# A change to a kernel

A Trainium2 kernel in raw Bass. Each change is traced through the code before it is run; then its result is given, and at the end why.

## The inputs

From the reference program:

~~~python
kernel_name = 'mk_decoder_preln_d1_seqx_r4_3f988f'
~~~

The reference program's inputs, by name, type and shape:

~~~text
x: float32 [4, 512, 512]
ctx_1024: float32 [4, 512, 256]
L0_attn_Wq: float32 [512, 512]
L0_attn_Wk: float32 [512, 512]
L0_attn_Wv: float32 [512, 512]
L0_attn_Wo: float32 [512, 512]
L0_xattn_Wq: float32 [128, 256]
L0_xattn_bq: float32 [128]
L0_xattn_Wk: float32 [128, 256]
L0_xattn_bk: float32 [128]
L0_ffn_gate_W_packed: int32 [4096, 256]
L0_ffn_gate_scales: float32 [4096, 16]
L0_ffn_up_W_packed: int32 [4096, 256]
L0_ffn_up_scales: float32 [4096, 16]
L0_ffn_down_W_packed: int32 [512, 2048]
L0_ffn_down_scales: float32 [512, 128]
~~~

## The kernel

This version passes the check below. Parts that the changes do not touch are left out, as marked.

~~~python
from contextlib import ExitStack
import numpy as np
import concourse.bass as bass
from concourse import mybir
F32 = mybir.dt.float32
F16 = mybir.dt.float16
I32 = mybir.dt.int32
U32 = mybir.dt.uint32
I16 = mybir.dt.int16
U8 = mybir.dt.uint8
ALU = mybir.AluOpType
ACT = mybir.ActivationFunctionType
AX = mybir.AxisListType
RMAX = bass.bass_isa.ReduceOp.max
P = 128
B, T, D = 4, 512, 512
HEADS, DH = 16, 32
C, DX = 256, 128
F = 4096
QBLOCK = 32
TT = T // P
KT = D // P
HG = HEADS // 4
UNITS = HG * TT
NB = F // 256
HALF = 768
EPS = 1e-5
XS = 2.0 ** 11
QS = 2.0 ** -18
AS = 2.0 ** 14
TOP = 127 + 12
CAP = 127 + 60
LUT = 2.0 ** 14
NEG = -3.0e38
WEIGHTS = ("q", "k", "v", "o")
SG, SU, SD = 4, 5, 6
class Steps:
    def __init__(self, eng, sem, base, per):
        self.eng, self.sem, self.base, self.per, self.k = eng, sem, base, per, 0
    def mark(self, ins):
        ins.then_inc(self.sem, 1)
        self.k += 1
    def settle(self):
        self.eng.wait_ge(self.sem, self.base + self.k)
    def end(self):
        assert self.k == self.per, (self.k, self.per)
def decoder_layer(nc, x, ctx_1024, Wq, Wk, Wv, Wo, xWq, xbq, xWk, xbk, gate_p, gate_s, up_p, up_s, down_p, down_s, out):
    with ExitStack() as ctx:
        def sem(name):
            return ctx.enter_context(nc.semaphore(name))
        def psum(name, shape, dt):
            return ctx.enter_context(nc.psum_tensor(name, shape, dt))
        def keep(name, shape, dt):
            return ctx.enter_context(nc.sbuf_tensor(name, shape, dt))
        packed_t = nc.dram_tensor("packed_t", (2 * NB, P, HALF), I16, kind="Internal").ap()
        scale_t = nc.dram_tensor("scale_t", (2 * NB, 8, HALF), F32, kind="Internal").ap()
        qk_dram = nc.dram_tensor("qk_dram", (2, 2, D, T), F16, kind="Internal").ap()
        xf_dram = nc.dram_tensor("xf_dram", (B, P, 2 * KT * T), F16, kind="Internal").ap()
        bank = [psum(f"bank{i}", [P, 512], F32) for i in range(8)]
        X = keep("X", [P, B * TT, D], F32)
# ... lines 61 to 63 left out
        C_EXP, C_NEXP, C_O, C_G, C_I, C_OUT, C_SG, C_SU, C_SD = (col[:, i:i + 1] for i in range(9))
        tmpc = keep("tmpc", [P, 4], F32)
        first = ExitStack()
        def sb(name, shape, dt):
            return first.enter_context(nc.sbuf_tensor(name, shape, dt))
# ... lines 69 to 74 left out
        V = sb("V", [P, TT, D], F32)
        v_tail = sb("v_tail", [P, 2, D], F32)
        prob = sb("prob", [P, 2, 4, T], F32)
        prob_t = sb("prob_t", [P, 2, 4, T], F32)
# ... lines 79 to 87 left out
        o_sum = sb("o_sum", [P, T], F32)
        den = sb("den", [P, 2, 4], F32)
        den_all = sb("den_all", [P, 2, 4], F32)
        r_col = sb("r_col", [P, 2, 4], F32)
        r_den = sb("r_den", [P, 2, P], F32)
        mask = sb("mask", [P, 5 * P], F32)
        ident = sb("ident", [P, P], F32)
# ... lines 95 to 106 left out
        pk_t = sb("pk_t", [P, 2, HALF], I16)
# ... lines 108 to 119 left out
        def sb2(name, shape, dt):
            return second.enter_context(nc.sbuf_tensor(name, shape, dt))
# ... lines 122 to 133 left out
        inter = sb2("inter", [P, 2, T], F32)
        hid = sb2("hid", [P, 2, 2, T], F16)
        second.close()
        ld_w, ld_s, ld_x0, ld_x, ld_small = (sem(n) for n in ("ld_w", "ld_s", "ld_x0", "ld_x", "ld_small"))
# ... lines 138 to 151 left out
        qk_in, t_full = [sem(f"qk_in{i}") for i in range(4)], sem("t_full")
        pt_act, pt_dve, av_done, o_done, o_hi, o_lo = (sem(n) for n in ("pt_act", "pt_dve", "av_done", "o_done", "o_hi", "o_lo"))
        den_done, rcol_done, rden_out = (sem(n) for n in ("den_done", "rcol_done", "rden_out"))
        wo_full, x1_done, mix_full, x2_done = (sem(n) for n in ("wo_full", "x1_done", "mix_full", "x2_done"))
        ct_full, ct_done, qkx_full, qkx_done = (sem(n) for n in ("ct_full", "ct_done", "qkx_full", "qkx_done"))
        en_full, en_max, en_exp, en_step, att_full, att_hi, att_lo = (
            sem(n) for n in ("en_full", "en_max", "en_exp", "en_step", "att_full", "att_hi", "att_lo"))
        pk_conv, pk_full, pk_out0, pk_out1, pk_stored = (sem(n) for n in ("pk_conv", "pk_full", "pk_out0", "pk_out1", "pk_stored"))
        xf_stored = sem("xf_stored")
        in_pk, in_xf = [sem("in_pk0"), sem("in_pk1")], [sem("in_xf0"), sem("in_xf1")]
        dq_step, dq_full, dq_hi, dq_lo = (sem(n) for n in ("dq_step", "dq_full", "dq_hi", "dq_lo"))
        g_full, u_full, g_out, sq_out, cube_out, th_out = (sem(n) for n in ("g_full", "u_full", "g_out", "sq_out", "cube_out", "th_out"))
        gel_out, int_out, hid_hi, hid_lo, down_done, acc_full, acc_out = (
            sem(n) for n in ("gel_out", "int_out", "hid_hi", "hid_lo", "down_done", "acc_full", "acc_out"))
        out_stored, passed = sem("out_stored"), sem("passed")
        LN_PARTS = 2 * TT + 3 + 9 + TT
        ROWS = 4 * UNITS
        wide = [min(T, (i + 2) * P) for i in range(TT)]
        def alone(eng, sem, value):
            eng.wait_ge(sem, value)
            eng.sem_inc(passed, 1)
        def walk(body):
            def run(eng):
                with eng.Fori(0, B - 1) as n:
                    body(n, False)
                body(B - 1, True)
            return run
        block = ctx.enter_context(nc.Block())
        @block.sync
        def _(sp):
            sp.sem_inc(xf_stored, 16)
# ... lines 183 to 194 left out
            def load_ctx(n):
                if not isinstance(n, int) or n > 0:
                    sp.wait_ge(ct_full, n * 2)
                sp.dma_start(c_in[:], ctx_1024[n].rearrange("(t p) c -> p t c", p=P) if isinstance(n, int)
                             else ctx_1024[bass.ds(n, 1)].rearrange("a (t p) c -> p (a t) c", p=P)).then_inc(ld_ctx, 16)
            def stack_heads(n):
                def fetch(g):
                    c, which = g // 2, g % 2
                    sp.wait_ge(qk_in[g % 4], n * 32 + 16 * (g // 4) + 16)
                    for part in range(4):
                        hl = part % 2 if which == 0 else part // 2
                        sp.dma_start(stack[32 * part:32 * part + 32, which, 4 * c:4 * c + 4, :],
                                     qk_dram[which, hl, P * c:P * c + P, :].rearrange("(j d) t -> d j t", d=DH)).then_inc(stacked[g % 4], 16)
                for g in range(2 * HG):
                    c, which = g // 2, g % 2
# ... lines 210 to 215 left out
            for i in range(2):
                sp.wait_ge(st_out, 8 * (i + 1))
                for kk in range(2):
                    hb, piece = (0, kk) if i == 0 else (kk, 2 * (1 - kk))
                    dst = scale_t.rearrange("(n a) k c -> k n a c", a=2)[:, :, hb, 256 * piece:256 * piece + 256]
                    sp.dma_start(dst, gu_st[i][8 * kk:8 * kk + 8, :].rearrange("k (n c) -> k n c", n=NB)).then_inc(st_stored, 16)
            sp.wait_ge(st_out, 17)
            for nb in range(NB):
                sp.dma_start(scale_t[2 * nb + 1, :, 256:768], d_st[8 * nb:8 * nb + 8, :]).then_inc(st_stored, 16)
            stack_heads(0)
            def load_packed(nb):
                for i, src in enumerate((gate_p, up_p)):
                    rows = src.rearrange("(n p r) w -> n p r w", p=P, r=2)
                    sp.dma_start(pk_in[:, 2 * i:2 * i + 2, :], rows[bass.ds(nb, 1)].rearrange("a p r w -> p (a r) w")).then_inc(ld_pk, 16)
                cols = down_p.rearrange("(t p) (n w) -> n p t w", p=P, w=P)
                sp.dma_start(pk_in[:, 4:6, :].rearrange("p a (b w) -> p (a b) w", w=P),
                             cols[bass.ds(nb, 1)].rearrange("a p t w -> p (a t) w")).then_inc(ld_pk, 16)
            def body(n, last):
# ... lines 234 to 237 left out
                for r in range(NB // B):
                    nb = first_nb + r
                    if r + 1 < NB // B:
                        sp.wait_ge(pk_conv, nb + 1)
                        load_packed(nb + 1)
                    sp.wait_ge(pk_out0, nb + 1)
                    sp.dma_start(packed_t[bass.ds(2 * nb, 1)].rearrange("a p c -> p (a c)"), pk_t[:, 0]).then_inc(pk_stored, 16)
                    sp.wait_ge(pk_out1, nb + 1)
                    sp.dma_start(packed_t[bass.ds(2 * nb + 1, 1)].rearrange("a p c -> p (a c)"), pk_t[:, 1]).then_inc(pk_stored, 16)
                sp.wait_ge(pk_stored, 32 * (first_nb + NB // B))
                if not last:
                    stack_heads(n + 1)
# ... lines 250 to 253 left out
            sp.wait_ge(xf_stored, 16 * B + 16)
            sp.wait_ge(pk_stored, 16 * 2 * NB)
            sp.wait_ge(st_stored, 16 * (4 + NB))
            def load_half(hb, slot, ready):
                sp.dma_start(pk_in2[:, slot], packed_t[bass.ds(hb, 1)].rearrange("a p c -> p (a c)")).then_inc(in_pk[ready], 16)
                rows = scale_t[bass.ds(hb, 1)]
                sp.dma_start(sc_in[:, slot], bass.AP(rows.tensor, rows.offset, [[HALF, 8], [0, 16], [1, HALF]])).then_inc(in_pk[ready], 16)
            def load_xf(b, slot, ready):
                sp.dma_start(xf[:, slot].rearrange("p a k t -> p (a k t)"),
                             xf_dram[bass.ds(b, 1)].rearrange("a p c -> p (a c)")).then_inc(in_xf[ready], 16)
# ... lines 264 to 268 left out
            def mlp_loads(i2, odd, dequant, nxt):
                it = 2 * i2 + odd
                if dequant:
                    sp.wait_ge(dq_full, it + 3)
                    load_half(it + 4, odd, odd)
                if nxt:
                    if not isinstance(it, int) or it > 0:
                        sp.wait_ge(down_done, 4 * it - 1 + 1)
                    load_xf((it + 1) % B, 1 - odd, 1 - odd)
            def store(it):
                sp.wait_ge(acc_out, it + 1)
                sp.dma_start(out[it % B].rearrange("(t p) d -> p t d", p=P), X[:, (it % B) * TT:(it % B + 1) * TT, :]).then_inc(out_stored, 16)
# ... lines 281 to 292 left out
        def _(pool):
# ... lines 294 to 303 left out
            def value_sums(n):
                pool.wait_ge(v_out, n * TT + TT)
                nc.gpsimd.tensor_tensor(v_tail[:, 1], V[:, 2], V[:, 3], ALU.add).then_inc(vt_step, 1)
                pool.wait_ge(vt_step, n * 2 + 1)
                nc.gpsimd.tensor_tensor(v_tail[:, 0], v_tail[:, 1], V[:, 1], ALU.add).then_inc(vt_step, 1)
            pool.wait_ge(st_stored, 16 * (4 + NB))
            value_sums(0)
            def body(n, last):
                for r in range(NB // B):
                    nb = n * (NB // B) + r
                    if r > 0:
                        pool.wait_ge(pk_full, 2 * nb)
                    alone(pool, ld_pk, (nb + 1) * 48)
                    nc.gpsimd.tensor_copy(pk_16[:].rearrange("p a w -> p (a w)"),
                                          pk_in[:].rearrange("p a w -> p (a w)").bitcast(U8)
                                          .rearrange("p (c four) -> p c four", four=4)[:, :, 0]).then_inc(pk_conv, 1)
                if not last:
                    value_sums(n + 1)
            walk(body)(pool)
        @block.tensor
        def _(pe):
            def three(o, lhs, rhs, first, stop):
                pe.matmul(o, lhs(0), rhs(0), start=first, stop=False)
                pe.matmul(o, lhs(0), rhs(1), start=False, stop=False)
                return pe.matmul(o, lhs(1), rhs(0), start=False, stop=stop)
            def spread(st, n, banks):
                for k in range(KT):
                    for t in range(TT):
                        if st < 2:
                            src = xn[:, t, P * k:P * k + P]
                        else:
                            src = xn[:, t, 256 * (k // 2) + k % 2:256 * (k // 2) + 256:2]
                        mm = pe.transpose(bank[banks + k][:, P * t:P * t + P], src, ident[:])
                    mm.then_inc(spread_full[st], 1)
            def qkv(n, groups):
                for g in groups:
                    bk = bank[g % 4]
                    if g == 0:
                        pe.wait_ge(spread_lo[0], n * KT + KT)
                    if g >= 4:
                        pe.wait_ge(qk_lo, n * 8 + min(g - 3, 8))
                    for k in range(KT):
                        if g < 8:
                            w, c = g % 2, g // 2
                            mm = three(bk[:], lambda a: w_split[:, a, w, k, P * c:P * c + P], lambda a: xt[:, a, k, :], k == 0, k == KT - 1)
                        else:
                            t = g - 8
                            mm = three(bk[:], lambda a: xt[:, a, k, P * t:P * t + P], lambda a: w_split[:, a, 2, k, :], k == 0, k == KT - 1)
                    mm.then_inc(qkv_full, 1)
            def scores(n, u, j):
                hg, i = u // TT, u % TT
                if i == 0 and j == 0:
                    for g in (2 * hg, 2 * hg + 1):
                        pe.wait_ge(stacked[g % 4], n * 128 + 64 * (g // 4) + 64)
                if u > 0:
                    pe.wait_ge(exp_done, n * ROWS + 4 * (u - 1) + j + 1)
                h = 4 * hg + j
                pe.matmul(bank[j][:, 0:wide[i]], stack[:, 0, h, P * i:P * i + P], stack[:, 1, h, 0:wide[i]],
                          start=True, stop=True).then_inc(s_full, 1)
            def turn(n, u, j):
                i = u % TT
                pe.wait_ge(exp_done, n * ROWS + 4 * u + j + 1)
                if u == 0 and j == 0:
                    pe.wait_ge(att_lo, n * KT + KT)
                if j >= 2:
                    pe.wait_ge(pt_act, n * 3 * UNITS + 3 * u + j - 1)
                elif u > 0:
                    if j == 0:
                        pe.wait_ge(pt_act, n * 3 * UNITS + 3 * u)
                    else:
                        pe.wait_ge(pt_dve, n * UNITS + u)
                    if i == 0:
                        pe.wait_ge((pk_out0, pk_out1)[j], n * (NB // B) + u // TT)
                for k in range(wide[i] // P):
                    mm = pe.transpose(bank[4 + j % 2][:, P * k:P * k + P], prob[:, u % 2, j, P * k:P * k + P], ident[:])
                mm.then_inc(t_full, 1)
            def values(n, u):
                hg, i = u // TT, u % TT
                pe.wait_ge(pt_act, n * 3 * UNITS + 3 * u + 3)
                pe.wait_ge(pt_dve, n * UNITS + u + 1)
                if u == 0:
                    pe.wait_ge(vt_step, n * 2 + 2)
                if u >= 2:
                    pe.wait_ge(o_done, n * UNITS + u - 1)
                blocks = wide[i] // P
                out_bank = bank[6 + u % 2]
                for k in range(blocks):
                    beyond = k == blocks - 1 and i < TT - 1
                    v = v_tail[:, i, :] if beyond and i < 2 else V[:, k, :]
                    for j in range(4):
                        h = 4 * hg + j
                        pe.matmul(out_bank[32 * j:32 * j + 32, 0:P], v[:, DH * h:DH * h + DH],
                                  prob_t[:, u % 2, j, P * k:P * k + P], start=(k == 0), stop=(k == blocks - 1))
                pe.wait_ge(rcol_done, n * UNITS + u + 1)
                for j in range(4):
                    mm = pe.matmul(out_bank[32 * j:32 * j + 32, P:2 * P], r_col[:, u % 2, j:j + 1].to_broadcast([P, DH]), ident[:], start=True, stop=True)
                mm.then_inc(av_done, 1)
            def out_proj(n):
                pe.wait_ge(o_lo, n * HG + HG)
                pe.wait_ge(pk_out0, (n + 1) * (NB // B))
                pe.wait_ge(pk_out1, (n + 1) * (NB // B))
                for t in range(TT):
                    for k in range(KT):
                        mm = three(bank[4 + t][:], lambda a: o_t[:, a, k, P * t:P * t + P], lambda a: w_split[:, a, 3, k, :], k == 0, k == KT - 1)
                    mm.then_inc(wo_full, 1)
            def mix(n):
                pe.wait_ge(spread_lo[1], n * KT + KT)
                pe.wait_ge(att_lo, n * KT + KT)
                for t in range(TT):
                    for k in range(KT):
                        mm = three(bank[4 + t][:], lambda a: o_t[:, a, k, P * t:P * t + P], lambda a: att_t[:, a, k, :], k == 0, k == KT - 1)
                    mm.then_inc(mix_full, 1)
            def context_in(n):
                pe.wait_ge(ld_ctx, n * 16 + 16)
                for cc in range(2):
                    for t in range(TT):
                        mm = pe.transpose(bank[4 + cc][:, P * t:P * t + P], c_in[:, t, P * cc:P * cc + P], ident[:])
                    mm.then_inc(ct_full, 1)
            def context_qk(n):
                pe.wait_ge(ct_done, n * 2 + 2)
                for i in range(2):
                    for cc in range(2):
                        mm = pe.matmul(bank[6 + i][:], xw_t[:, cc, i, :], c_t[:, cc, :], start=(cc == 0), stop=(cc == 1))
                    mm.then_inc(qkx_full, 1)
            def energies(n):
                pe.wait_ge(qkx_done, n * 2 + 2)
                for m in range(TT):
                    pe.matmul(bank[4 + m][:], qk_x[:, 0, P * m:P * m + P], qk_x[:, 1, :], start=True, stop=True).then_inc(en_full, 1)
            def context_out(n):
                pe.wait_ge(en_step, n * 5 + 5)
                for k in range(KT):
                    for m in range(TT):
                        mm = pe.transpose(bank[4 + k][:, P * m:P * m + P], e_p[:, m, P * k:P * k + P], ident[:])
                    mm.then_inc(att_full, 1)
            def repack(n, r):
                nb = n * (NB // B) + r
                pe.wait_ge(pk_conv, nb + 1)
                for half in range(2):
                    if half == 0:
                        pe.wait_ge(pt_act, n * 3 * UNITS + 3 * (TT * r + 3) + 3)
                    else:
                        pe.wait_ge(pt_dve, n * UNITS + TT * r + 4)
                    bk = bank[4 + half][:].bitcast(F16)
                    tiles = [[(0, 0), (1, 0)], [(0, 1), (1, 1)], [(2, 0), (3, 0)]] if half == 0 else \
                            [[(2, 1), (3, 1)], [(4, 0), (4, 1)], [(5, 0), (5, 1)]]
                    for q in range(3):
                        for e, (a, w) in enumerate(tiles[q]):
                            mm = pe.transpose(bk[:, 256 * q + P * e:256 * q + P * e + P], pk_16[:, a, P * w:P * w + P], ident16[:])
                    mm.then_inc(pk_full, 1)
            pe.wait_ge(const_done, 3)
            pe.wait_ge(ld_s, 48)
            for i in range(2):
                for q in range(8):
                    if i > 0:
                        pe.wait_ge(st_out, q + 1)
                    for e in range(4):
                        mm = pe.transpose(bank[q][0:16, P * e:P * e + P], gs_in[:, i, 4 * q + e, :], ident[:])
                    mm.then_inc(st_full, 1)
            pe.wait_ge(st_out, 9)
            for t in range(KT):
                mm = pe.transpose(bank[0][:, P * t:P * t + P], ds_in[:, t, :], ident[:])
            mm.then_inc(st_full, 1)
            pe.wait_ge(ld_small, 64)
            pe.wait_ge(st_out, 10)
            for cc in range(2):
                for i in range(2):
                    mm = pe.transpose(bank[1][:, 256 * cc + P * i:256 * cc + P * i + P], xw[:, i, P * cc:P * cc + P], ident[:])
            mm.then_inc(xw_full, 1)
            pe.wait_ge(st_out, 17)
# ... lines 473 to 507 left out
                if nxt:
                    context_out(n + 1)
            between(-1, False, True)
            def body(n, last):
                pe.wait_ge(v_out, n * TT + TT)
                for j in range(4):
                    scores(n, 0, j)
                for u in range(UNITS):
                    for j in range(4):
                        if u + 1 < UNITS:
                            scores(n, u + 1, j)
                        turn(n, u, j)
                        if j == 2 and u > 0:
                            values(n, u - 1)
                    if u % TT == TT - 1:
                        repack(n, u // TT)
                values(n, UNITS - 1)
                if not last:
                    pe.wait_ge(ln_done[0], (n + 2) * TT)
                    pe.wait_ge(exp_done, (n + 1) * ROWS)
                    spread(0, n + 1, 0)
                between(n, True, not last)
                if last:
                    pe.wait_ge(spread_lo[2], B * KT)
            walk(body)(pe)
            def gate_up(it, par, s):
# ... lines 534 to 539 left out
                for which in range(2):
                    done = (g_full, u_full)[which]
                    bk = bank[2 * (s % 2) + which]
                    if not (isinstance(it, int) and it == 0 and s < 2):
                        pe.wait_ge((sq_out, int_out)[which], 4 * it + s - 1)
                    for k in range(KT):
                        kk, nib = k // 2, k % 2
                        if which == 0:
                            off, at = 0, 256 * kk
                        else:
                            off, at = (0, 512) if kk == 0 else (1, 0)
                        slot = g4 + 2 * nbl + off
                        def w(a):
                            if isinstance(slot, int):
                                return ring[:, a, slot, nib, at + P * r:at + P * r + P]
                            return ring[:, a, bass.ds(slot, 1), nib, at + P * r:at + P * r + P].rearrange("p a c -> p (a c)")
                        mm = three(bk[:], w, lambda a: xf[:, par, a, k, :], k == 0, k == KT - 1)
                    mm.then_inc(done, 1)
            def down(it, par, s):
# ... lines 559 to 564 left out
                def w(a):
                    if isinstance(slot, int):
                        return ring[:, a, slot, r, 256:768]
                    return ring[:, a, bass.ds(slot, 1), r, 256:768].rearrange("p a c -> p (a c)")
# ... lines 569 to 571 left out
            def iteration(it, par, nxt):
                for s in range(4):
                    if s < 3:
                        gate_up(it, par, s + 1)
                    elif nxt:
                        gate_up(it + 1, 1 - par, 0)
                    down(it, par, s)
# ... lines 579 to 587 left out
        def _(act):
            def spread_heads(st, n, banks):
                dst = xt if st == 0 else o_t
                for k in range(KT):
                    act.wait_ge(spread_full[st], n * KT + k + 1)
                    nc.scalar.activation(dst[:, 0, k, :], bank[banks + k][:], ACT.Copy, scale=XS).then_inc(spread_hi[st], 1)
            def qkv_heads(n, groups):
                for g in groups:
                    act.wait_ge(qkv_full, n * 12 + g + 1)
                    if g < 8:
                        if g >= 4:
                            act.wait_ge(qk_in[g % 4], n * 32 + 16)
                        elif not isinstance(n, int) or n > 0:
                            act.wait_ge(qk_in[g % 4], n * 32)
                        nc.scalar.activation(qk[:, g % 4, 0, :], bank[g % 4][:], ACT.Copy, scale=QS).then_inc(qk_hi, 1)
                    else:
                        nc.scalar.copy(V[:, g - 8, :], bank[g % 4][:]).then_inc(v_out, 1)
            def exp(n, u, j):
                i = u % TT
                act.wait_ge(shift_done, n * ROWS + 4 * u + j + 1)
                if u >= 2:
                    act.wait_ge(t_full, n * ROWS + 4 * (u - 2) + j + 1)
                nc.scalar.activation(prob[:, u % 2, j, 0:wide[i]], bank[j][:, 0:wide[i]], ACT.Exp,
                                     bias=nmx[:, u % 2, j:j + 1], accum_out=den[:, u % 2, j:j + 1]).then_inc(exp_done, 1)
            def turned(n, u, j):
                i = u % TT
                act.wait_ge(t_full, n * ROWS + 4 * u + j + 1)
                if u >= 2:
                    act.wait_ge(av_done, n * UNITS + u - 1)
                nc.scalar.copy(prob_t[:, u % 2, j, 0:wide[i]], bank[4 + j % 2][:, 0:wide[i]]).then_inc(pt_act, 1)
            def recip_out(n, u):
                act.wait_ge(av_done, n * UNITS + u + 1)
                nc.scalar.copy(r_den[:, u % 2, :], bank[6 + u % 2][:, P:2 * P]).then_inc(rden_out, 1)
            def out_head(n, hg):
                act.wait_ge(o_done, n * UNITS + 4 * hg + 4)
                if hg == 0:
                    act.wait_ge(xf_stored, n * 16 + 16)
                nc.scalar.copy(o_t[:, 0, hg, :], o_sum[:]).then_inc(o_hi, 1)
            def repacked(n, r):
                nb = n * (NB // B) + r
                act.wait_ge(pk_full, 2 * nb + 1)
                if r > 0:
                    act.wait_ge(pk_stored, 32 * nb)
                nc.scalar.copy(pk_t[:, 0], bank[4][:].bitcast(F16)[:, 0:HALF]).then_inc(pk_out0, 1)
            def context_in(n):
                for cc in range(2):
                    act.wait_ge(ct_full, n * 2 + cc + 1)
                    nc.scalar.copy(c_t[:, cc, :], bank[4 + cc][:]).then_inc(ct_done, 1)
            def context_qk(n):
                for i in range(2):
                    act.wait_ge(qkx_full, n * 2 + i + 1)
                    nc.scalar.activation(qk_x[:, i, :], bank[6 + i][:], ACT.Identity, bias=xb[:, i:i + 1]).then_inc(qkx_done, 1)
            def energy_exp(n):
                for m in range(TT):
                    act.wait_ge(en_max, n * TT + m + 1)
                    nc.scalar.activation(e_p[:, m, :], bank[4 + m][:], ACT.Exp, bias=x_nm[:, m:m + 1],
                                         accum_out=x_den[:, m:m + 1]).then_inc(en_exp, 1)
            def context_heads(n):
                for k in range(KT):
                    act.wait_ge(att_full, n * KT + k + 1)
                    nc.scalar.copy(att_t[:, 0, k, :], bank[4 + k][:]).then_inc(att_hi, 1)
            def between(n, prev, nxt):
                if nxt:
# ... lines 651 to 676 left out
            act.wait_ge(xw_full, 1)
            nc.scalar.copy(xw_t[:].rearrange("p a b c -> p (a b c)"), bank[1][:]).then_inc(xw_done, 1)
            spread_heads(0, 0, 0)
            act.wait_ge(ld_small, 64)
            act.wait_ge(st_stored, 16 * (4 + NB))
            between(-1, False, True)
            def body(n, last):
                act.wait_ge(att_full, n * KT + KT)
                for u in range(UNITS):
                    for j in range(4):
                        exp(n, u, j)
                        if j >= 2:
                            turned(n, u, j - 2)
                        elif j == 0 and u > 0:
                            turned(n, u - 1, 2)
                        if j == 1 and u % TT == 0 and u > 0:
                            repacked(n, u // TT - 1)
                        if j == 1 and u >= 2:
                            recip_out(n, u - 2)
                        if j == 0 and u % TT == 2 and u > TT:
                            out_head(n, u // TT - 1)
                turned(n, UNITS - 1, 2)
                repacked(n, HG - 1)
                recip_out(n, UNITS - 2)
                recip_out(n, UNITS - 1)
                out_head(n, HG - 1)
                if not last:
                    spread_heads(0, n + 1, 0)
                between(n, True, not last)
            walk(body)(act)
            act.wait_ge(xf_stored, 16 * B + 16)
            act.wait_ge(pk_stored, 16 * 2 * NB)
            def dequant(hb, slot):
                act.wait_ge(dq_full, hb + 1)
                nc.scalar.copy(ring[:, 0, slot] if isinstance(slot, int) else ring[:, 0, bass.ds(slot, 1)].rearrange("p a b c -> p (a b) c"),
                               w_full[:]).then_inc(dq_hi, 1)
            def gate(it, s):
                q = s % 2
                step = 4 * it + s
                early = isinstance(it, int) and it == 0 and s < 2
                act.wait_ge(g_full, step + 1)
                if not early:
# ... lines 719 to 726 left out
                if not early:
                    act.wait_ge(down_done, step - 1)
                nc.scalar.copy(hid[:, q, 0], inter[:, q]).then_inc(hid_hi, 1)
            def iteration(it, deq, nxt):
                for s in range(4):
                    if s < 3:
                        gate(it, s + 1)
                    elif nxt:
                        gate(it + 1, 0)
                    if s == 0 and deq:
                        if not isinstance(it, int) or it > 0:
                            act.wait_ge(down_done, 4 * it)
                        dequant(it + 4, (it + 4) % 8)
# ... lines 740 to 749 left out
        def _(dve):
            def norm_part(st, n, part):
                tile = lambda t: X[:, t, :] if isinstance(t, int) else X[:, bass.ds(t, 1), :].rearrange("p a d -> p (a d)")
                t = part % TT
                if part >= TT:
                    alone(dve, ln_step[st], n * (LN_PARTS - TT) + min(part, LN_PARTS - TT))
                if part < TT:
                    ins = nc.vector.bn_stats(st6[:, t, :], tile(n * TT + t))
                elif part < 2 * TT:
                    ins = nc.vector.bn_aggr(mv[:, t, :], st6[:, t, :])
                elif part == 2 * TT:
                    ins = nc.vector.tensor_scalar(var[:], mv[:, :, 1], EPS, None, ALU.add)
                elif part == 2 * TT + 1:
                    ins = nc.vector.tensor_scalar(rsi[:], var[:].bitcast(I32), 1, None, ALU.logical_shift_right)
                elif part == 2 * TT + 2:
                    ins = nc.vector.tensor_scalar(rs[:, 0].bitcast(I32), rsi[:], -1.0, float(0x5F3759DF), ALU.mult, ALU.add)
                elif part < LN_PARTS - TT:
                    newton = (part - 2 * TT) % 3
                    if newton == 0:
                        ins = nc.vector.tensor_tensor(rs[:, 1], rs[:, 0], rs[:, 0], ALU.mult)
                    elif newton == 1:
                        ins = nc.vector.scalar_tensor_tensor(rs[:, 1], rs[:, 1], -0.5, var[:], ALU.mult, ALU.mult)
                    else:
                        ins = nc.vector.scalar_tensor_tensor(rs[:, 0], rs[:, 1], 1.5, rs[:, 0], ALU.add, ALU.mult)
                else:
                    t = part - (LN_PARTS - TT)
                    nc.vector.tensor_scalar(xn[:, t, :], tile(n * TT + t), mv[:, t, 0:1], rs[:, 0, t:t + 1],
                                            ALU.subtract, ALU.mult).then_inc(ln_done[st], 1)
                    return
                ins.then_inc(ln_step[st], 1)
            def norm(st, n):
                for part in range(LN_PARTS):
                    norm_part(st, n, part)
            def spread_tails(st, n, banks):
                dst = xt if st == 0 else o_t
                for k in range(KT):
                    dve.wait_ge(spread_hi[st], n * KT + k + 1)
                    nc.vector.scalar_tensor_tensor(dst[:, 1, k, :], bank[banks + k][:], XS, dst[:, 0, k, :],
                                                   ALU.mult, ALU.subtract).then_inc(spread_lo[st], 1)
            def qkv_tails(n, groups):
                for g in groups:
                    dve.wait_ge(qk_hi, n * 8 + g + 1)
                    nc.vector.scalar_tensor_tensor(qk[:, g % 4, 1, :], bank[g % 4][:], QS, qk[:, g % 4, 0, :],
                                                   ALU.mult, ALU.subtract).then_inc(qk_lo, 1)
            def row_max(n, u, j):
                i = u % TT
                alone(dve, s_full, n * ROWS + 4 * u + j + 1)
                nc.vector.tensor_tensor_reduce(out=bank[j][:, 0:wide[i]], in0=bank[j][:, 0:wide[i]],
                                               in1=mask[:, P * (3 - i):P * (3 - i) + wide[i]], scale=C_EXP,
                                               scalar=0.0 if i < TT - 1 else NEG, op0=ALU.mult, op1=ALU.max,
                                               accum_out=mx[:, u % 2, j:j + 1]).then_inc(max_done, 1)
            def shift(n, u, j):
                dve.wait_ge(max_done, n * ROWS + 4 * u + j + 1)
                nc.vector.tensor_scalar(nmx[:, u % 2, j:j + 1], mx[:, u % 2, j:j + 1], -1.0, None, ALU.mult).then_inc(shift_done, 1)
            def turned(n, u):
                i = u % TT
                dve.wait_ge(t_full, n * ROWS + 4 * u + 4)
                if u >= 2:
                    dve.wait_ge(av_done, n * UNITS + u - 1)
                nc.vector.tensor_copy(prob_t[:, u % 2, 3, 0:wide[i]], bank[5][:, 0:wide[i]]).then_inc(pt_dve, 1)
            def all_tokens(n, u):
                i = u % TT
                dve.wait_ge(exp_done, n * ROWS + 4 * u + 4)
                ins = nc.vector.scalar_tensor_tensor(den_all[:, u % 2, :], prob[:, u % 2, :, wide[i] - 1], float(T - wide[i]), den[:, u % 2, :],
                                                     ALU.mult, ALU.add)
                ins.then_inc(den_done, 1)
            def reciprocals(n, u):
                dve.wait_ge(den_done, n * UNITS + u + 1)
                nc.vector.reciprocal(r_col[:, u % 2, :], den_all[:, u % 2, :]).then_inc(rcol_done, 1)
            def divide(n, u):
                hg, i = u // TT, u % TT
                if i == 0 and hg > 0:
                    dve.wait_ge(o_hi, n * HG + hg)
                    dve.wait_ge(o_lo, n * HG + hg)
                dve.wait_ge(rden_out, n * UNITS + u + 1)
                nc.vector.scalar_tensor_tensor(o_sum[:, P * i:P * i + P], bank[6 + u % 2][:, 0:P], QS, r_den[:, u % 2, :],
                                               ALU.mult, ALU.mult).then_inc(o_done, 1)
            def out_tail(n, hg):
                dve.wait_ge(o_hi, n * HG + hg + 1)
                nc.vector.tensor_tensor(o_t[:, 1, hg, :], o_sum[:], o_t[:, 0, hg, :], ALU.subtract).then_inc(o_lo, 1)
            def repacked(n, r):
                nb = n * (NB // B) + r
                dve.wait_ge(pk_full, 2 * nb + 2)
                if r > 0:
                    dve.wait_ge(pk_stored, 32 * nb)
                nc.vector.tensor_copy(pk_t[:, 1], bank[5][:].bitcast(F16)[:, 0:HALF]).then_inc(pk_out1, 1)
            def residual(n, full, banks, factor, done):
                for t in range(TT):
                    dve.wait_ge(full, n * TT + t + 1)
                    at = n * TT + t
                    xv = X[:, at, :] if isinstance(at, int) else X[:, bass.ds(at, 1), :].rearrange("p a d -> p (a d)")
                    nc.vector.scalar_tensor_tensor(xv, bank[banks + t][:], factor, xv, ALU.mult, ALU.add).then_inc(done, 1)
                alone(dve, done, n * TT + TT)
            def context(n):
                for m in range(TT):
                    dve.wait_ge(en_full, n * TT + m + 1)
                    nc.vector.tensor_reduce(x_nm[:, m:m + 1], bank[4 + m][:], AX.X, ALU.max, negate=True).then_inc(en_max, 1)
                dve.wait_ge(en_exp, n * TT + TT)
                nc.vector.reciprocal(x_rden[:], x_den[:]).then_inc(en_step, 1)
                dve.wait_ge(en_step, n * 5 + 1)
                for m in range(TT):
                    nc.vector.tensor_scalar(e_p[:, m, :], e_p[:, m, :], x_rden[:, m:m + 1], AS, ALU.mult, ALU.mult).then_inc(en_step, 1)
            def context_tails(n):
                for k in range(KT):
                    dve.wait_ge(att_hi, n * KT + k + 1)
                    nc.vector.tensor_tensor(att_t[:, 1, k, :], bank[4 + k][:], att_t[:, 0, k, :], ALU.subtract).then_inc(att_lo, 1)
# ... lines 856 to 903 left out
            def pair(dst, a, s, b):
                steps.mark(nc.vector.scalar_tensor_tensor(dst, a, s, b, ALU.mult, ALU.mult))
            def one(dst, a, s):
                steps.mark(nc.vector.tensor_scalar(dst, a, s, None, ALU.mult))
# ... lines 908 to 923 left out
                dve.wait_ge(w_hi, w + 1)
                nc.vector.scalar_tensor_tensor(w_split[:, 1, w], w_raw[:, w], fac[:, w:w + 1], w_split[:, 0, w],
                                               ALU.mult, ALU.subtract).then_inc(w_lo, 1)
            spread_tails(0, 0, 0)
            dve.wait_ge(w_lo, 4)
            between(-1, False, True)
            dve.wait_ge(const_done, 3)
            dve.wait_ge(ld_x, 16 * (B - 1))
            def body(n, last):
                for u in range(UNITS):
                    for j in range(4):
                        row_max(n, u, j)
                        if j == 0 and u > 0:
                            all_tokens(n, u - 1)
                        if j == 1 and u > 0:
                            turned(n, u - 1)
                        if j == 2 and u > 0:
                            reciprocals(n, u - 1)
                        if j == 3 and u >= 2:
                            divide(n, u - 2)
                        shift(n, u, j)
                        if j == 1 and u % TT == 0 and u > 0:
                            repacked(n, u // TT - 1)
                        if j == 2 and u % TT == 2 and u > TT:
                            out_tail(n, u // TT - 1)
                        part = (4 * u + j) // 2 - 2
                        if not last and j % 2 == 0 and 0 <= part < LN_PARTS:
                            norm_part(0, n + 1, part)
                all_tokens(n, UNITS - 1)
                turned(n, UNITS - 1)
                reciprocals(n, UNITS - 1)
                repacked(n, HG - 1)
                divide(n, UNITS - 2)
                divide(n, UNITS - 1)
                out_tail(n, HG - 1)
                if not last:
                    spread_tails(0, n + 1, 0)
                between(n, True, not last)
            walk(body)(dve)
            dve.wait_ge(xf_stored, 16 * B + 16)
            dve.wait_ge(pk_stored, 16 * 2 * NB)
            def dequant(hb, slot, par):
                steps = Steps(dve, dq_step, hb * 6, 6)
                dve.wait_ge(in_pk[par], 32 * (hb // 2) + 32)
                words = pk_in2[:, par].bitcast(U32)
# ... lines 969 to 980 left out
                sc = sc_in[:, par]
                nc.vector.tensor_tensor(w_full[:], codes[:].rearrange("p a c -> p (a c)").bitcast(F16).rearrange("p (a c) -> p a c", a=2),
                                        sc.unsqueeze(1).to_broadcast([P, 2, HALF]), ALU.mult).then_inc(dq_full, 1)
                dve.wait_ge(dq_hi, hb + 1)
                lo, hi = (ring[:, a, slot] if isinstance(slot, int) else ring[:, a, bass.ds(slot, 1)].rearrange("p a b c -> p (a b) c") for a in (1, 0))
                nc.vector.tensor_tensor(lo, w_full[:], hi, ALU.subtract).then_inc(dq_lo, 1)
            def gate(it, s):
                q = s % 2
                step = 4 * it + s
                early = isinstance(it, int) and it == 0 and s < 2
                dve.wait_ge(sq_out, step + 1)
                if not early:
# ... lines 993 to 1001 left out
            def add_out(it):
                dve.wait_ge(down_done, 4 * it + 4)
                for t in range(TT):
                    at = (it % B) * TT + t
                    xv = X[:, at, :] if isinstance(at, int) else X[:, bass.ds(at, 1), :].rearrange("p a d -> p (a d)")
                    ins = nc.vector.scalar_tensor_tensor(xv, bank[4 + t][:], C_OUT, xv, ALU.mult, ALU.add)
                ins.then_inc(acc_out, 1)
            def iteration(it, par, deq, nxt):
                for s in range(4):
                    if s < 3:
                        gate(it, s + 1)
                    elif nxt:
                        gate(it + 1, 0)
                    if s == 0 and deq:
                        dequant(it + 4, (it + 4) % 8, par)
                add_out(it)
# ... lines 1018 to 1028 left out
FAC_STEPS = 6 + 10
GELU_A = 0.7978845608028654
GELU_B = 0.044715
_INS = ["x", "ctx_1024", "L0_attn_Wq", "L0_attn_Wk", "L0_attn_Wv", "L0_attn_Wo", "L0_xattn_Wq", "L0_xattn_bq",
        "L0_xattn_Wk", "L0_xattn_bk", "L0_ffn_gate_W_packed", "L0_ffn_gate_scales", "L0_ffn_up_W_packed",
        "L0_ffn_up_scales", "L0_ffn_down_W_packed", "L0_ffn_down_scales"]
_OUTS = [((4, 512, 512), "float32")]
def kernel(**inputs):
# ... lines 1037 to 1042 left out
    for name in _INS:
        a = _np.ascontiguousarray(inputs[name])
        arrays[f"in_{name}_dram"] = a
        args.append(nc.dram_tensor(f"in_{name}_dram", a.shape, _mybir.dt.from_np(a.dtype), kind="ExternalInput").ap())
    for i, (shape, dtype) in enumerate(_OUTS):
        dt = _mybir.dt.from_np(_np.dtype(dtype))
        args.append(nc.dram_tensor(f"out_{i}_dram", shape, dt, kind="ExternalOutput").ap())
# ... lines 1050 to 1054 left out
~~~

## The check

Each version is built for the chip and then run in the instruction-level simulator with its race detector on. The run must end, and the outputs must be finite and agree with the reference within bounds. A version can fail by a data race, a semaphore race, a deadlock, NaN or inf, wrong values, a read of memory that it has not written, or a refusal by the build. The simulator fills memory that was never written with NaN and refuses most reads of bytes that still belong to an earlier tile.

## Change 1, to the kernel above

~~~diff
--- before.py
+++ after.py
@@ -167,6 +167,18 @@
         LN_PARTS = 2 * TT + 3 + 9 + TT
         ROWS = 4 * UNITS
         wide = [min(T, (i + 2) * P) for i in range(TT)]
+        def turn_slot(h):
+            return h + 2 * (h // 16)
+        def pack_slot(r, half):
+            return 18 * r + 16 + half
+        def turn_bank(slot):
+            return bank[(4, 5, 7)[slot % 3]]
+        def turn_read(n, slot):
+            r, h = slot // 18, slot % 18
+            if h >= 16:
+                return (pk_out0, pk_out1)[h - 16], n * (NB // B) + r + 1
+            u, j = (16 * r + h) // 4, h % 4
+            return (pt_act, n * 3 * UNITS + 3 * u + j + 1) if j < 3 else (pt_dve, n * UNITS + u + 1)
         def alone(eng, sem, value):
             eng.wait_ge(sem, value)
             eng.sem_inc(passed, 1)
@@ -361,21 +373,14 @@
                 pe.matmul(bank[j][:, 0:wide[i]], stack[:, 0, h, P * i:P * i + P], stack[:, 1, h, 0:wide[i]],
                           start=True, stop=True).then_inc(s_full, 1)
             def turn(n, u, j):
-                i = u % TT
+                i, slot = u % TT, turn_slot(4 * u + j)
                 pe.wait_ge(exp_done, n * ROWS + 4 * u + j + 1)
-                if u == 0 and j == 0:
+                if slot == 0:
                     pe.wait_ge(att_lo, n * KT + KT)
-                if j >= 2:
-                    pe.wait_ge(pt_act, n * 3 * UNITS + 3 * u + j - 1)
-                elif u > 0:
-                    if j == 0:
-                        pe.wait_ge(pt_act, n * 3 * UNITS + 3 * u)
-                    else:
-                        pe.wait_ge(pt_dve, n * UNITS + u)
-                    if i == 0:
-                        pe.wait_ge((pk_out0, pk_out1)[j], n * (NB // B) + u // TT)
+                if slot >= 3:
+                    pe.wait_ge(*turn_read(n, slot - 3))
                 for k in range(wide[i] // P):
-                    mm = pe.transpose(bank[4 + j % 2][:, P * k:P * k + P], prob[:, u % 2, j, P * k:P * k + P], ident[:])
+                    mm = pe.transpose(turn_bank(slot)[:, P * k:P * k + P], prob[:, u % 2, j, P * k:P * k + P], ident[:])
                 mm.then_inc(t_full, 1)
             def values(n, u):
                 hg, i = u // TT, u % TT
@@ -386,17 +391,17 @@
                 if u >= 2:
                     pe.wait_ge(o_done, n * UNITS + u - 1)
                 blocks = wide[i] // P
-                out_bank = bank[6 + u % 2]
+                at = 2 * P * (u % 2)
                 for k in range(blocks):
                     beyond = k == blocks - 1 and i < TT - 1
                     v = v_tail[:, i, :] if beyond and i < 2 else V[:, k, :]
                     for j in range(4):
                         h = 4 * hg + j
-                        pe.matmul(out_bank[32 * j:32 * j + 32, 0:P], v[:, DH * h:DH * h + DH],
+                        pe.matmul(bank[6][32 * j:32 * j + 32, at:at + P], v[:, DH * h:DH * h + DH],
                                   prob_t[:, u % 2, j, P * k:P * k + P], start=(k == 0), stop=(k == blocks - 1))
                 pe.wait_ge(rcol_done, n * UNITS + u + 1)
                 for j in range(4):
-                    mm = pe.matmul(out_bank[32 * j:32 * j + 32, P:2 * P], r_col[:, u % 2, j:j + 1].to_broadcast([P, DH]), ident[:], start=True, stop=True)
+                    mm = pe.matmul(bank[6][32 * j:32 * j + 32, at + P:at + 2 * P], r_col[:, u % 2, j:j + 1].to_broadcast([P, DH]), ident[:], start=True, stop=True)
                 mm.then_inc(av_done, 1)
             def out_proj(n):
                 pe.wait_ge(o_lo, n * HG + HG)
@@ -439,11 +444,8 @@
                 nb = n * (NB // B) + r
                 pe.wait_ge(pk_conv, nb + 1)
                 for half in range(2):
-                    if half == 0:
-                        pe.wait_ge(pt_act, n * 3 * UNITS + 3 * (TT * r + 3) + 3)
-                    else:
-                        pe.wait_ge(pt_dve, n * UNITS + TT * r + 4)
-                    bk = bank[4 + half][:].bitcast(F16)
+                    pe.wait_ge(*turn_read(n, pack_slot(r, half) - 3))
+                    bk = turn_bank(pack_slot(r, half))[:].bitcast(F16)
                     tiles = [[(0, 0), (1, 0)], [(0, 1), (1, 1)], [(2, 0), (3, 0)]] if half == 0 else \
                             [[(2, 1), (3, 1)], [(4, 0), (4, 1)], [(5, 0), (5, 1)]]
                     for q in range(3):
@@ -517,7 +519,7 @@
                         if u + 1 < UNITS:
                             scores(n, u + 1, j)
                         turn(n, u, j)
-                        if j == 2 and u > 0:
+                        if j == 3 and u > 0:
                             values(n, u - 1)
                     if u % TT == TT - 1:
                         repack(n, u // TT)
@@ -614,10 +616,10 @@
                 act.wait_ge(t_full, n * ROWS + 4 * u + j + 1)
                 if u >= 2:
                     act.wait_ge(av_done, n * UNITS + u - 1)
-                nc.scalar.copy(prob_t[:, u % 2, j, 0:wide[i]], bank[4 + j % 2][:, 0:wide[i]]).then_inc(pt_act, 1)
+                nc.scalar.copy(prob_t[:, u % 2, j, 0:wide[i]], turn_bank(turn_slot(4 * u + j))[:, 0:wide[i]]).then_inc(pt_act, 1)
             def recip_out(n, u):
                 act.wait_ge(av_done, n * UNITS + u + 1)
-                nc.scalar.copy(r_den[:, u % 2, :], bank[6 + u % 2][:, P:2 * P]).then_inc(rden_out, 1)
+                nc.scalar.copy(r_den[:, u % 2, :], bank[6][:, 2 * P * (u % 2) + P:2 * P * (u % 2) + 2 * P]).then_inc(rden_out, 1)
             def out_head(n, hg):
                 act.wait_ge(o_done, n * UNITS + 4 * hg + 4)
                 if hg == 0:
@@ -628,7 +630,7 @@
                 act.wait_ge(pk_full, 2 * nb + 1)
                 if r > 0:
                     act.wait_ge(pk_stored, 32 * nb)
-                nc.scalar.copy(pk_t[:, 0], bank[4][:].bitcast(F16)[:, 0:HALF]).then_inc(pk_out0, 1)
+                nc.scalar.copy(pk_t[:, 0], turn_bank(pack_slot(r, 0))[:].bitcast(F16)[:, 0:HALF]).then_inc(pk_out0, 1)
             def context_in(n):
                 for cc in range(2):
                     act.wait_ge(ct_full, n * 2 + cc + 1)
@@ -693,7 +695,7 @@
                             repacked(n, u // TT - 1)
                         if j == 1 and u >= 2:
                             recip_out(n, u - 2)
-                        if j == 0 and u % TT == 2 and u > TT:
+                        if j == 1 and u % TT == 2 and u > TT:
                             out_head(n, u // TT - 1)
                 turned(n, UNITS - 1, 2)
                 repacked(n, HG - 1)
@@ -806,7 +808,7 @@
                 dve.wait_ge(t_full, n * ROWS + 4 * u + 4)
                 if u >= 2:
                     dve.wait_ge(av_done, n * UNITS + u - 1)
-                nc.vector.tensor_copy(prob_t[:, u % 2, 3, 0:wide[i]], bank[5][:, 0:wide[i]]).then_inc(pt_dve, 1)
+                nc.vector.tensor_copy(prob_t[:, u % 2, 3, 0:wide[i]], turn_bank(turn_slot(4 * u + 3))[:, 0:wide[i]]).then_inc(pt_dve, 1)
             def all_tokens(n, u):
                 i = u % TT
                 dve.wait_ge(exp_done, n * ROWS + 4 * u + 4)
@@ -822,7 +824,7 @@
                     dve.wait_ge(o_hi, n * HG + hg)
                     dve.wait_ge(o_lo, n * HG + hg)
                 dve.wait_ge(rden_out, n * UNITS + u + 1)
-                nc.vector.scalar_tensor_tensor(o_sum[:, P * i:P * i + P], bank[6 + u % 2][:, 0:P], QS, r_den[:, u % 2, :],
+                nc.vector.scalar_tensor_tensor(o_sum[:, P * i:P * i + P], bank[6][:, 2 * P * (u % 2):2 * P * (u % 2) + P], QS, r_den[:, u % 2, :],
                                                ALU.mult, ALU.mult).then_inc(o_done, 1)
             def out_tail(n, hg):
                 dve.wait_ge(o_hi, n * HG + hg + 1)
@@ -832,7 +834,7 @@
                 dve.wait_ge(pk_full, 2 * nb + 2)
                 if r > 0:
                     dve.wait_ge(pk_stored, 32 * nb)
-                nc.vector.tensor_copy(pk_t[:, 1], bank[5][:].bitcast(F16)[:, 0:HALF]).then_inc(pk_out1, 1)
+                nc.vector.tensor_copy(pk_t[:, 1], turn_bank(pack_slot(r, 1))[:].bitcast(F16)[:, 0:HALF]).then_inc(pk_out1, 1)
             def residual(n, full, banks, factor, done):
                 for t in range(TT):
                     dve.wait_ge(full, n * TT + t + 1)
@@ -933,16 +935,16 @@
                 for u in range(UNITS):
                     for j in range(4):
                         row_max(n, u, j)
-                        if j == 0 and u > 0:
+                        if j == 0 and u >= 3:
+                            divide(n, u - 3)
+                        if j == 1 and u > 0:
                             all_tokens(n, u - 1)
-                        if j == 1 and u > 0:
+                        if j == 2 and u > 0:
                             turned(n, u - 1)
-                        if j == 2 and u > 0:
+                        if j == 3 and u > 0:
                             reciprocals(n, u - 1)
-                        if j == 3 and u >= 2:
-                            divide(n, u - 2)
                         shift(n, u, j)
-                        if j == 1 and u % TT == 0 and u > 0:
+                        if j == 2 and u % TT == 0 and u > 0:
                             repacked(n, u // TT - 1)
                         if j == 2 and u % TT == 2 and u > TT:
                             out_tail(n, u // TT - 1)
@@ -953,6 +955,7 @@
                 turned(n, UNITS - 1)
                 reciprocals(n, UNITS - 1)
                 repacked(n, HG - 1)
+                divide(n, UNITS - 3)
                 divide(n, UNITS - 2)
                 divide(n, UNITS - 1)
                 out_tail(n, HG - 1)
~~~

### Trace

1. The hunks, in order:
 - New helpers `turn_slot`, `pack_slot`, `turn_bank`, `turn_read` map transposes and packs onto banks 4, 5, 7.
 - `turn` takes its bank from the slot and waits on the reader of slot-3.
 - `values` writes only bank 6, at columns `at = 2*P*(u%2)`.
 - `repack` uses the slot banks and waits on slot-3.
 - PE `body` moves `values(u-1)` from j==2 to j==3.
 - ACT `turned`, `recip_out` and `repacked` read the new banks, and `out_head` moves to j==1.
 - DVE `turned`, `divide` and `repacked` read the new banks.
 - DVE `body` puts `divide(u-3)` at j==0, `all_tokens` at 1, `turned` at 2, `reciprocals` at 3, `repacked` at 2. The tail gains `divide(UNITS-3)`.

2. Slot arithmetic. Each group has 16 turns and 2 packs, so 18 slots.
 - h=15 gives slot 15, bank 4. The packs take 16 (bank 5) and 17 (bank 7), and h=16 gives slot 18, bank 4. Slot 71 is the last pack, bank 7.
 - `turn_read(n,15)` gives u=3, j=3, so `pt_dve >= 16n+4`. `turn_read(n,16)` gives `pk_out0 >= 4n+1`. `turn_read(n,14)` gives `pt_act >= 48n+12`.
 - Each is exactly the count after that reader, so reuse of banks 4, 5 and 7 is ordered.

3. Do slots 1 and 2 touch a bank still held by the context work? Slot 0 waits `att_lo >= n*KT+KT`, and slots 1 and 2 follow on PE. `context_tails` reads banks 4 to 7 before those increments. Bank 7 is covered with bank 5.

4. Does a moved wait close a cycle?
 - Take the group edge, u=4. `repack(0)` half 1 waits `turned(3,2)`, which ACT issues after `exp(4,0)`. That needs `shift(4,0)`, after DVE `divide(1)`.
 - `divide(1)` needs `recip_out(1)` at ACT u=3, j=1, which needs `values(1)`, issued at PE u=2, j=3. All of that precedes.
 - `turn(4,0)` waits DVE `turned(3)` at (4,2), which needs only scores already issued. `turn(4,2)` waits `pk_out1` at DVE (4,2), also before `shift(4,3)`.
 - `out_head(0)` at ACT (6,1) needs `o_done` 4, from `divide(3)` at DVE (6,0). `out_tail(0)` at (6,2) follows. `divide(4)` at (7,0) waits counts 1 and 1, both produced.
 - The tail's `divide(13)` supplies the 14 that `values(15)` awaits. No cycle appears.

5. Operands reused after the moves.
 - `all_tokens(u-1)` at (u,1) reads `prob[(u-1)%2]` and `den`. Their overwrite by `exp(u+1,0)` waits `shift(u+1,0)`, later on DVE.
 - `r_den[u%2]` is rewritten by `recip_out(u+2)`, which waits `values(u+2)`, which waits `o_done >= u+1`, meaning `divide(u)` is complete. Both close.

6. Accumulation in the shared bank 6. `start=True` for the other half clears the has_written bits of bank and quadrant, not data (the Trainium skill, PSUM page). Each unit's sums finish before the denominator matmuls start, and the next unit's start comes later on PE. No open group loses its bits.

7. Bank 6 across engines: formerly consecutive units had separate banks, 6 and 7. The PSUM page says TensorE writes and VectorE or ScalarE accesses of the same bank and quadrant collide even at disjoint columns. So must every read of unit u-1 be ordered with `values(u)`?
 - ACT, in the loop: `recip_out(u-1)` is at ACT (u+1,1). PE issues `values(u)` after `turn(u+1,3)`, which waits `exp_done` for `exp(u+1,3)`. ScalarE is strict FIFO by that page, and that exp comes after `recip_out(u-1)`. The move to j==3 closes this pair.

8. DVE, in the loop: `divide(u-1)` is now at DVE (u+2,0). Take u=1: `values(1)` on PE at (2,3), `divide(0)` on DVE at (3,0).
 - `values(1)` waits `exp_done` 12 through `turn(2,3)`, `pt_act` 6, `pt_dve` 2, and `rcol_done` 2 midway. `o_done` is not awaited since u<2. The latest DVE event among these is `shift(2,3)`, feeding `exp(2,3)`. `divide(0)` lies after it.
 - `divide(0)` follows `row_max(3,0)`, which waits `s_full` 13, from `scores(3,0)` at PE (2,0), before `values(1)`. It also waits `rden_out` 1, from `recip_out(0)` at ACT (2,1). Neither implies `values(1)` finished.
 - So PE writes bank 6 columns 256:512 on all four quadrants while DVE may read columns 0:128 of bank 6, with no edge in either direction.

9. Middle trip, u=8: `values(8)` waits `o_done >= 16n+7`, i.e. `divide(6)`. `divide(7)` at DVE (10,0) waits `rden_out` 16n+8 and `scores(10,0)` from PE (9,0). `values(8)` sits at PE (9,3). Again no edge. DVE needs only one `row_max` after `shift(9,3)`, while PE needs `exp(9,3)` plus four transposes, so the spans lie close and overlap is plausible.

10. Last trip: `values(15)` follows `repack(n,3)` and waits `pt_act` 48, `pt_dve` 16, `o_done` 14 and `rcol_done` 16. ACT's tail runs `turned(15,2)`, `repacked(3)`, then `recip_out(14)`, waiting only `av_done` 15. `repacked(3)` waits the first pack half, issued before `values(15)`. So ACT's read of bank 6 columns 128:256 is unordered with PE's writes to 256:512. `divide(14)` has the same gap. Here step 7's closing exp does not exist.

11. The other readers: `out_proj` writes banks 4 to 7 after `o_lo` 4, `pk_out0` and `pk_out1`, which cover bank 6's last divide and bank 7's last pack. The left-out lines of `between` run outside these loops and cannot add an edge inside them.

12. Weighing: slots, counts, data bytes and progress hold. The missing order is on bank 6, first between `values(1)` and `divide(0)`, and repeated in later units and in the tail. Columns are disjoint, so values would stay right if overlap were tolerated, but a bank conflict is a race under the check. The forecast is a bank race between PE and DVE on bank 6.

Verdict before the run: it fails with a data race (chance of passing: 12 in 100).

### Result

The version failed with a data race.

~~~text
PsumBankConflict: PSUM bank conflict (core 0): PE WRITE(bank6) and the earlier DVE READ(bank6) both use PSUM bank 6, partitions 0-31, and nothing orders them: the earlier instruction is DVE instruction #125 and engine PE is only synchronized with DVE instructions through #122.
Prior Instruction I-7098 : DVE TensorScalarPtr wait:S[rden_out]>=R[DVE_tmp_7032] out=[dt.float32@o_sum_set:[[512, 128], [1, 128]]] in=[dt.float32@bank6_set:[[512, 128], [1, 128]], 0.000003814697265625, dt.float32@r_den_set:[[256, 128], [1, 128]]] op0=AluOpType.mult reverse0=False op1=AluOpType.mult reverse1=False apply_transpose=False is_tensor_scalar_addr=False is_scalar_tensor_tensor=True is_tensor_tensor_scan=False negate_second_output=False  update:S[o_done]++1
Current Instruction I-1069 :  PE Matmult wait:S[pt_dve]>=R[PE_tmp_1048] out=[dt.float32@bank6_set+256:[[512, 32], [1, 128]]] in=[dt.float32@prob_t_set+2048:[[4096, 128], [1, 128]], dt.float32@V_set:[[2048, 128], [1, 32]]] start_tensor_calc=True stop_tensor_calc=False tile_size=(128, 32) tile_position=(0, 0) 
~~~

## Trying a fix

Step 8 found it: `bank6_set+256` is `values(1)` and the earlier DVE read is `divide(0)`; PE is synchronized through #122, not #125. `values(u)` must await `divide(u-1)`, which also covers `recip_out(u-1)` and step 10's tail. There `divide(13)` must precede `repacked`, avoiding deadlock.

~~~diff
--- before.py
+++ after.py
@@ -389,6 +389,6 @@
                 if u == 0:
                     pe.wait_ge(vt_step, n * 2 + 2)
-                if u >= 2:
-                    pe.wait_ge(o_done, n * UNITS + u - 1)
+                if u >= 1:
+                    pe.wait_ge(o_done, n * UNITS + u)
                 blocks = wide[i] // P
                 at = 2 * P * (u % 2)
@@ -955,6 +955,6 @@
                 turned(n, UNITS - 1)
                 reciprocals(n, UNITS - 1)
+                divide(n, UNITS - 3)
                 repacked(n, HG - 1)
-                divide(n, UNITS - 3)
                 divide(n, UNITS - 2)
                 divide(n, UNITS - 1)
~~~

Each `values(u)` now starts after both readers of unit u-1, because `divide(u-1)` itself waits for `recip_out(u-1)`. The risk is a deadlock. In the loop `divide(u-1)` needs only `scores(u+2,0)` and `recip_out(u-1)`, both fed before PE reaches `values(u)`. In the tail the swap frees `values(14)` from waiting on `repack(n,3)`, and `divide(14)` needs only `values(14)` and that pack. A pass is likely. Chance of passing: 88 in 100.

The patched version passed the check.

The run confirms the new `o_done` wait and the moved `divide` together; neither hunk ran alone, and the patched version was not run on a chip. The fault is cured; overlap of `values(u)` with unit u-1's reads is given up. "needs only `scores(u+2,0)` and `recip_out(u-1)`" is false: `divide(4)`, `divide(8)` and `divide(12)` also await `o_hi` and `o_lo`, whose producers PE has fed by then as well. "needs only `values(14)` and that pack" omits `pk_stored`.

## Why change 1 failed

The PSUM page of the Trainium skill says that two engines on one bank and quadrant at the same time collide even at disjoint columns, and the check refuses such a pair where nothing orders it. Before the change `out_bank = bank[6 + u % 2]` kept neighbouring units in separate banks, so a wait for unit u-2 was enough. A chip run that overlaps the accesses would get `PSUM_COLLISION` (status 1004), and the page says colliding reads mostly get wrong data.

The trace in hindsight. The forecast was right. Step 8 decided it and named the exact pair.

Step 7 is false in "The move to j==3 closes this pair": at j==2 `values(u)` would follow `turn(u+1,2)`, which waits for `exp(u+1,2)`, and that exp already comes after `recip_out(u-1)`. The pair is ordered in the loop at either place.

Step 9 is false in "`exp(9,3)` plus four transposes": u=9 has i=1 and `wide[1]` is 384, so `turn(9,3)` has three. Its lack of an edge stands, since `o_done` 16n+7 stops at `divide(6)`.

Step 4 says that `turned(3)` "needs only scores already issued". It also waits `t_full` 64n+16 and `av_done` 16n+2, both of which PE supplies before `turn(4,0)`, so its conclusion stands.

The second gap, step 10's `recip_out(14)` and `divide(14)` against `values(15)`, was not shown by the failing run, which stopped at the first conflict. The patched version closes it: `o_done` 16n+15 requires `divide(14)`, which requires `rden_out` 16n+15.

The failing run does not settle step 4's no-deadlock reasoning for that version. The patched version ran to its end, with an `o_done` wait added at u=1, counts one higher from u=2 on, and a different tail.

To carry over. When alternating buffers in separate PSUM banks are folded into column halves of one bank, recheck that any two accesses by different engines to that bank and quadrant are ordered, in one direction or the other, whichever half each uses. That covers TensorE writes against the other half's VectorE and ScalarE reads, and VectorE reads against ScalarE reads.
